# A change to a kernel

A Trainium2 kernel in raw Bass. Each change is traced through the code before it is run; then its result is given, and at the end why.

## The inputs

The reference program's inputs, by name, type and shape:

~~~text
x: float32 [3125, 256]
src: int32 [50000]
dst: int32 [50000]
edge_type_8: int32 [50000]
edge_weight: float32 [50000]
L0_gnn_weight: float32 [256, 256]
L0_gnn_attn_l: float32 [4, 64]
L0_gnn_attn_r: float32 [4, 64]
L0_ffn_W_fx: float32 [256, 512]
L0_ffn_b_fx: float32 [512]
L0_ffn_W_x: float32 [256, 512]
L0_ffn_b_x: float32 [512]
L0_ffn_W_slice: float32 [64, 64]
L0_ffn_b_slice: float32 [64]
L0_ffn_W_q: float32 [64, 64]
L0_ffn_W_k: float32 [64, 64]
L0_ffn_W_v: float32 [64, 64]
L0_ffn_W_out: float32 [512, 256]
L0_ffn_b_out: float32 [256]
L0_ffn_temperature: float32 [1, 8, 1, 1]
L1_gnn_W1: float32 [256, 128]
L1_gnn_b1: float32 [128]
L1_gnn_W2: float32 [128, 64]
L1_gnn_b2: float32 [64]
L1_gnn_W3: float32 [64, 128]
L1_gnn_b3: float32 [128]
L1_gnn_W4: float32 [128, 256]
L1_gnn_b4: float32 [256]
L1_ffn_gate_w: float32 [256, 16]
L1_ffn_gate_b: float32 [16]
L1_ffn_w1: float32 [16, 256, 512]
L1_ffn_b1: float32 [16, 512]
L1_ffn_w2: float32 [16, 512, 256]
L1_ffn_b2: float32 [16, 256]
L1_ffn_gamma: float32 [256]
L1_ffn_beta: float32 [256]
L2_gnn_ln6_g: float32 [256]
L2_gnn_ln6_b: float32 [256]
L2_gnn_W6: float32 [256, 256]
L2_gnn_b6: float32 [256]
L2_gnn_ln7_g: float32 [256]
L2_gnn_ln7_b: float32 [256]
L2_gnn_W7: float32 [256, 256]
L2_gnn_b7: float32 [256]
L2_gnn_Wp: float32 [256, 256]
L2_gnn_bp: float32 [256]
L2_ffn_sW1: float32 [256, 256]
L2_ffn_sb1: float32 [256]
L2_ffn_sW2: float32 [256, 128]
L2_ffn_sb2: float32 [128]
L2_ffn_sW3: float32 [128, 256]
L2_ffn_sb3: float32 [256]
L2_ffn_eW1: float32 [4, 256, 128]
L2_ffn_eb1: float32 [4, 128]
L2_ffn_eW2: float32 [4, 128, 64]
L2_ffn_eb2: float32 [4, 64]
L2_ffn_eW3: float32 [4, 64, 256]
L2_ffn_eb3: float32 [4, 256]
L2_ffn_gW: float32 [256, 4]
L2_ffn_gb: float32 [4]
L3_gnn_weight: float32 [8, 256, 256]
L3_gnn_bias: float32 [256]
L3_ffn_gate_w: float32 [256, 8]
L3_ffn_gate_b: float32 [8]
L3_ffn_w1: float32 [8, 256, 1024]
L3_ffn_b1: float32 [8, 1024]
L3_ffn_w2: float32 [8, 1024, 256]
L3_ffn_b2: float32 [8, 256]
~~~

## The kernel

This version passes the check below. Parts that the changes do not touch are left out, as marked.

~~~python
from contextlib import ExitStack, contextmanager
import concourse.bass as bass
from concourse import mybir
F32 = mybir.dt.float32
I32 = mybir.dt.int32
BF16 = mybir.dt.bfloat16
ALU = mybir.AluOpType
ACT = mybir.ActivationFunctionType
AX = mybir.AxisListType.X
N = 3125
T = 25
P = N // T
D = 256
K2 = D // 128
# ... lines 15 to 22 left out
EPS = 1e-5
# ... lines 24 to 46 left out
    _, values = nc.values_load_multi_w_load_instructions(
        kmap[0:1, bass.ds(at, n)], engines=(engine,), min_val=0, max_val=keys - 1,
        skip_runtime_bounds_check_because="counting_sort makes keys of 0..keys-1")
# ... lines 50 to 62 left out
    for engine in (g.block.sync, g.block.scalar, g.block.tensor, g.block.vector):
        engine(leave)
def bufs(nc, ctx, tag):
    def sb(name, shape, dt=F32):
        return ctx.enter_context(nc.sbuf_tensor(f"{tag}_{name}", shape, dt))
    def ps(name, shape, dt=F32):
        return ctx.enter_context(nc.psum_tensor(f"{tag}_{name}", shape, dt))
    def sem(name):
        return ctx.enter_context(nc.semaphore(f"{tag}_{name}"))
    return sb, ps, sem
def constants(nc, g):
    with ExitStack() as ctx:
        sb, ps, sem = bufs(nc, ctx, "const")
        filled, shaped = sem("filled"), sem("shaped")
        block = ctx.enter_context(stage(nc, g))
# ... lines 78 to 94 left out
        def _(dve):
            nc.vector.memset(g.ones[:, :], 1.0)
            nc.vector.memset(g.zeros[:, :], 0.0)
            nc.vector.memset(g.XN[96:128, :, :], 0.0)
def clear_semaphores(nc, g, wait=None):
# ... lines 100 to 102 left out
        def _(sp):
            if wait is not None:
                wait(sp)
            for first in (s for s in free if s - 1 not in free):
                last = next(s for s in range(first, free[-1] + 1) if s + 1 not in free)
                sp.sem_clear(range(first, last + 1))
    cleared = 4 * g.phase
    @g.block.gpsimd
    def _(pool):
        pool.wait_ge(g.phase_done, cleared)
class Norm:
    DVE_TILES = T // 2 + 1
    def __init__(self, nc, sb, sem, src, dst):
        self.nc, self.src, self.dst = nc, src, dst
        self.st = sb("st", [128, T, 6])
        self.mean, self.spread, self.var, self.std, self.rstd, self.shift = (
            sb(n, [128, T]) for n in ("mean", "spread", "var", "std", "rstd", "shift"))
        self.var_ready, self.std_ready, self.shift_ready, self.by_dve, self.by_act = (
            sem(n) for n in ("var_ready", "std_ready", "shift_ready", "by_dve", "by_act"))
    def start_dve(self, dve, taken=False):
        nc, st, mean, spread, var = self.nc, self.st, self.mean, self.spread, self.var
# ... lines 124 to 157 left out
def layer_norm(nc, g, tag, src, dst):
    with ExitStack() as ctx:
        sb, ps, sem = bufs(nc, ctx, tag)
        norm = Norm(nc, sb, sem, src, dst)
        block = ctx.enter_context(stage(nc, g))
        @block.vector
        def _(dve):
            norm.start_dve(dve)
            for t in range(norm.DVE_TILES):
                norm.tile_dve(t)
        @block.scalar
        def _(act):
            norm.start_act(act)
            for t in range(norm.DVE_TILES, T):
                norm.tile_act(t)
def linear(nc, g, tag, src, width, w_dram, bias_dram, nout, finish, prepare=None, turn=None, table=None,
# ... lines 174 to 176 left out
    SKEW, BANKS, PLACES = 2, 3, 4
    with ExitStack() as ctx:
        sb, ps, sem = bufs(nc, ctx, tag)
        in_sbuf = w_dram.shape[0] == 128 and len(w_dram.shape) == 3
        w = w_dram if in_sbuf else sb("w", [128, nk, nout])
        bias = sb("bias", [128, nout]) if bias_dram is not None else None
        function, scale_dram, shift_dram = turn or (ACT.Copy, None, None)
        columns = sb("columns", [128, 2, nk]) if turn else None
        xT = sb("xT", [128, PLACES, nk, P])
# ... lines 186 to 188 left out
        turned, turn_read, multiplied, put_away = (sem(m) for m in ("turned", "turn_read", "multiplied", "put_away"))
        stored = sem("stored")
        norm = Norm(nc, sb, sem, norm_of, src) if norm_of is not None else None
        block = ctx.enter_context(stage(nc, g))
# ... lines 193 to 241 left out
        def _(act):
# ... lines 243 to 246 left out
            for t in range(T):
# ... lines 248 to 252 left out
                if turn:
                    for k in range(nk):
                        last = nc.scalar.activation(xT[0:rows, t % PLACES, k, :], psT[0:rows, t % BANKS, k * P:(k + 1) * P], function,
                                                    bias=columns[0:rows, 1, k:k + 1],
# ... lines 257 to 275 left out
def counting_sort(nc, g, tag, key, p, keys, n, pos, hot, base=None, kmap=None, slots=0, tiles=None, beside=None, prepare=None):
    with ExitStack() as ctx:
        sb, ps, sem = bufs(nc, ctx, tag)
# ... lines 279 to 283 left out
        block = ctx.enter_context(stage(nc, g))
# ... lines 285 to 325 left out
        def _(pool):
            if beside is not None:
                pool.wait_ge(hot_made, 1)
                beside(pool)
        @block.tensor
        def _(pe):
            pe.wait_ge(counted, 1)
            nc.tensor.matmul(pE[0:p, 0:keys], g.tri[0:p, 0:p], total[0:p], start=True, stop=True)
            nc.tensor.matmul(pC[0:p, 0:keys], g.ones[0:p, 0:p], total[0:p], start=True,
                             stop=True).then_inc(summed, 1)
# ... lines 336 to 356 left out
    def _(pool):
        for w in range(NW):
            add_window(nc, g, pool, w, e)
        pool.wait_ge(g.counts_added, 16 * (EC + 1))
# ... lines 361 to 371 left out
def cells_of_edges(nc, g, ctx, src, dst, eweight, x_dram, XS):
    sb, ps, sem = bufs(nc, ctx, "edges")
# ... lines 374 to 380 left out
    cleared, loaded, blank, striped, x_loaded = (sem(m) for m in ("cleared", "loaded", "blank", "striped", "x_loaded"))
    ids_ready, ids_turned, digits_made, digits_stored = (
        sem(m) for m in ("ids_ready", "ids_turned", "digits_made", "digits_stored"))
# ... lines 384 to 387 left out
        psb, pps, _ = bufs(nc, passing, "cells")
# ... lines 389 to 428 left out
            def _(act):
                act.wait_ge(striped, 1)
                act.wait_ge(loaded, 96)
                for j in range(T):
                    if j == FIRST_FILLS:
                        act.wait_ge(digits_stored, 16 * DIGITS)
                    act.dma_start(g.count_cells[j * 128:(j + 1) * 128, :],
                                  e.stripe[:, MIDDLE - j * P:MIDDLE - j * P + N]).then_inc(g.counts_filled, 16)
            @block.tensor
            def _(pe):
                pe.wait_ge(ids_ready, 1)
                for c in range(ET // NT):
                    last = nc.tensor.transpose(pturn[0:NT, c, :], g.cell_id[:, c * NT:(c + 1) * NT], g.ident[:, :])
                last.then_inc(ids_turned, 1)
# ... lines 443 to 521 left out
class Earlier:
    RING, SCORES, SAME, BEHIND = 4, 2, 4, 2
    def __init__(self, nc, g, e, ctx):
        sb, ps, sem = bufs(nc, ctx, "same")
# ... lines 526 to 528 left out
        self.sums, self.away = sb("sums", [128, WT, PARTS]), sb("away", [128, WT])
        self.weight = sb("weight", [128, WT])
        self.later, self.ident, self.nothing = (sb(m, [128, 128], BF16) for m in ("later", "ident", "nothing"))
        self.scores = ps("scores", [128, self.SCORES, WT * 128])
        self.totals = ps("totals", [128, 2, 512])
        self.loaded = [sem(f"loaded{j}") for j in range(self.RING)]
# ... lines 535 to 537 left out
    def load(self, sp):
# ... lines 539 to 570 left out
        last = nc.tensor.matmul(self.scores[:, k % self.SCORES, n:n + 128], self.ident[:, :], self.later[:, :],
                                start=False, stop=True)
# ... lines 573 to 613 left out
def cells_and_degrees(nc, g, e):
    with ExitStack() as ctx:
        sb, ps, sem = bufs(nc, ctx, "deg")
# ... lines 617 to 624 left out
            def _(sp):
                same.load(sp)
# ... lines 627 to 654 left out
            def _(act):
                for k in range(ET):
                    same.compare(act, k)
# ... lines 658 to 694 left out
            def _(act):
                act.wait_ge(d1, 1)
                nc.scalar.activation(g.dinv1[0:P], g.dinv1[0:P], ACT.Sqrt).then_inc(d2, 1)
                nc.scalar.activation(g.dinv2[0:P], g.dinv2[0:P], ACT.Sqrt).then_inc(d2, 1)
# ... lines 699 to 708 left out
    def _(pool):
        for t in range(first * WT, min(last * WT, EC + 1)):
            add_weight(nc, g, pool, t)
        if last == NW:
            pool.wait_ge(g.weights_added, 16 * (EC + 1))
def aggregate(nc, g, tag, acc, table, width, weighted=False, field=0, loads=()):
    QUAD, BANKS = 4, 8
    with ExitStack() as ctx:
        sb, ps, sem = bufs(nc, ctx, tag)
# ... lines 718 to 723 left out
        before = [g.count(j, 16 * (ST // R)) - 16 * (ST // R) for j in range(R)]
        block = ctx.enter_context(stage(nc, g))
        @block.sync
        def _(sp):
            for load in loads:
                load(sp)
        @block.scalar
        def _(act):
            nc.scalar.copy(idx[:, :], g.slots[:, 0:ST, field]).then_inc(staged, 1)
# ... lines 733 to 779 left out
        block = ctx.enter_context(stage(nc, g))
        @block.sync
        def _(sp):
            sp.dma_start(dram.rearrange("(p t) d -> p t d", p=P), src[0:P, :, 0:width]).then_inc(stored, 16)
            sp.wait_ge(stored, value)
def layer0_gnn(nc, g, a, e, XS):
    with ExitStack() as ctx:
        sb, ps, sem = bufs(nc, ctx, "l0g")
# ... lines 788 to 795 left out
            def _(sp):
                sp.dma_start(w[:, :, 0:D], a["L0_gnn_weight"].rearrange("(k p) n -> p k n", p=128)).then_inc(w_loaded, 16)
                sp.dma_start(att[:, 0, :], a["L0_gnn_attn_l"].rearrange("h d -> (h d)").partition_broadcast(128)).then_inc(w_loaded, 16)
                sp.dma_start(att[:, 1, :], a["L0_gnn_attn_r"].rearrange("h d -> (h d)").partition_broadcast(128)).then_inc(w_loaded, 16)
            @block.vector
            def _(dve):
                dve.wait_ge(w_loaded, 48)
                for k, out in ((0, wl[:, :, :]), (1, w[:, :, D:D + 4])):
                    nc.vector.tensor_tensor(turned_att[:, :, :], w[:, :, 0:D], wide(att[:, k, :], 128, K2, D), ALU.mult)
                    dve.drain()
                    nc.vector.tensor_reduce(out, turned_att[:, :, :].rearrange("p k (h d) -> p k h d", h=4), AX, ALU.add)
                    dve.drain()
                dve.wait_ge(e.gathered, e.all_gathered)
        def put(dve, i, product, bias):
            return nc.vector.tensor_copy(row(XT, i), product)
# ... lines 811 to 848 left out
            def _(act):
                act.wait_ge(centred, 1)
                nc.scalar.activation(AL[0:P], AL[0:P], ACT.Exp).then_inc(powers, 1)
HEADS, GROUPS = 8, 64
C4 = HEADS * GROUPS // 128
def layer0_ffn(nc, g, a):
    with ExitStack() as ctx:
        sb, ps, sem = bufs(nc, ctx, "f0")
# ... lines 857 to 860 left out
        with ExitStack() as sub:
# ... lines 862 to 867 left out
            loaded, spread, made = sem1("loaded"), sem1("spread"), sem1("made")
            block = sub.enter_context(stage(nc, g))
            @block.sync
            def _(sp):
                sp.dma_start(wxT[:, :, :], a["L0_ffn_W_x"].rearrange("(h c) d -> c h d", c=64)).then_inc(loaded, 16)
                sp.dma_start(wsl[:, :], a["L0_ffn_W_slice"]).then_inc(loaded, 16)
                with nc.allow_non_contiguous_dma("a few hundred values"):
                    sp.dma_start(bx[:, :], a["L0_ffn_b_x"].rearrange("(h c) -> c h", c=64)).then_inc(loaded, 16)
                sp.dma_start(bsl[:, :], a["L0_ffn_b_slice"].partition_broadcast(128)).then_inc(loaded, 16)
                sp.dma_start(temp[:, :], a["L0_ffn_temperature"].rearrange("a h b c -> (a h b c)").partition_broadcast(128)).then_inc(loaded, 16)
                sp.wait_ge(loaded, 80)
# ... lines 879 to 907 left out
        def put(dve, i, product, bias):
            return nc.vector.tensor_tensor(row(SW, i), product, bxs[0:P, :], ALU.add)
# ... lines 910 to 934 left out
            def _(act):
                for c in range(T // G):
                    sw, _ = group(c)
                    act.wait_ge(centred, c + 1)
                    nc.scalar.activation(sw, sw, ACT.Exp).then_inc(powers, 1)
        with ExitStack() as sub:
            sb1, ps1, sem1 = bufs(nc, sub, "f0t")
            S = sb1("S", [128, C4, D + 1])
            with ExitStack() as inner:
                sb2, ps2, sem2 = bufs(nc, inner, "f0u")
# ... lines 945 to 949 left out
                def _(act):
                    for t in range(T):
                        if t >= G:
                            act.wait_ge(used, t - G + 1)
                        nc.scalar.copy(xs[0:P, t % G, :], SW[0:P, t, :]).then_inc(staged, 1)
# ... lines 955 to 969 left out
                def _(dve):
                    nc.vector.memset(xe[:, :, D:D + 1], 1.0)
                    for t in range(T):
                        if t >= G:
                            dve.wait_ge(used, t - G + 1)
                        nc.vector.tensor_copy(xe[0:P, t % G, 0:D], g.XN[0:P, t, :]).then_inc(staged_x, 1)
                    dve.wait_ge(opened, 1)
                    nc.vector.tensor_copy(S[:, :, :], pS[:, :, 0:D + 1])
# ... lines 978 to 983 left out
def slice_attention(nc, g, a, S, M):
    HG = HEADS * GROUPS
    with ExitStack() as ctx:
        sb, ps, sem = bufs(nc, ctx, "sa")
# ... lines 988 to 997 left out
        loaded, pe_done, dve_done, act_done, moved = (sem(m) for m in ("loaded", "pe_done", "dve_done", "act_done", "moved"))
        block = ctx.enter_context(stage(nc, g))
# ... lines 1000 to 1012 left out
        def _(dve):
            nc.vector.tensor_scalar(rn[:, :], S[:, :, D], 1e-5, None, ALU.add)
            dve.drain()
            nc.vector.reciprocal(rn[:, :], rn[:, :])
# ... lines 1017 to 1031 left out
            nc.vector.tensor_tensor(att[:, :, :], scores, deep(top[:, :], 64, HEADS, 64), ALU.subtract).then_inc(dve_done, 1)
# ... lines 1033 to 1035 left out
            nc.vector.reciprocal(top[:, :], top[:, :])
# ... lines 1037 to 1044 left out
        def _(act):
            act.wait_ge(dve_done, 5)
            nc.scalar.activation(att[:, :, :], att[:, :, :], ACT.Exp, scale=64 ** -0.5).then_inc(act_done, 1)
        @block.tensor
        def _(pe):
            pe.wait_ge(dve_done, 1)
            for c in range(C4):
                for kk in range(K2):
                    nc.tensor.transpose(pA[:, kk, c * 128:(c + 1) * 128], S[:, c, kk * 128:(kk + 1) * 128], g.ident[:, :])
                last = nc.tensor.transpose(pB[0:1, 0, c * 128:(c + 1) * 128], S[:, c, D:D + 1], g.ident[:, :])
# ... lines 1055 to 1076 left out
            for h in range(HEADS):
                last = nc.tensor.transpose(pB[0:64, 2, h * 64:(h + 1) * 64], att[:, h, :], g.ident[0:64, 0:64])
# ... lines 1079 to 1084 left out
def scaled(nc, out, factor):
    return lambda dve, t, product, bias: nc.vector.tensor_scalar(
        out[0:P, t, :], product, factor[0:P, t:t + 1], None, ALU.mult)
def layer1_table(nc, g, a):
    Z128 = g.XN[:, :, 0:128]
    linear(nc, g, "g1a", g.XN, D, a["L1_gnn_W1"], None, 128, scaled(nc, Z128, g.dinv1), norm_of=g.X)
EXPERT_LOADS = 4
# ... lines 1092 to 1114 stand in the diff
        block = ctx.enter_context(stage(nc, g))
        @block.sync
        def _(sp):
            for out, name in ((w2, "W2"), (w3, "W3"), (w4, "W4")):
# ... lines 1119 to 1124 stand in the diff
                if i >= BLOCKS:
                    sp.wait_ge(summed, i - BLOCKS + 1)
                j = i % T
                for c in range(0, N, PIECE):
                    sp.dma_start(blocks[:, i % BLOCKS, c:c + PIECE],
                                 g.count_cells[j * 128:(j + 1) * 128, c:c + PIECE]).then_inc(loaded[i % BLOCKS], 16)
        @block.tensor
        def _(pe):
            def turn(p, j):
                m = TURN[p] + j
                pe.wait_ge(u_ready, m + 1)
                if m >= 2:
                    pe.wait_ge(turn_read, m - 1)
                nc.tensor.transpose(psT[0:WIDTH[p], m % 2, 0:P], u[0:P, m % 2, 0:WIDTH[p]], g.ident[0:P, 0:P]).then_inc(turned, 1)
            def multiply(p, j):
                m = TURN[p] + j
                out, w, rows = {0: (64, w2, 128), 2: (128, w3, 64), 3: (D, w4, 128)}[p]
                pe.wait_ge(turn_read, m + 1)
                if m >= 2:
                    pe.wait_ge(made_read, m - 1)
                nc.tensor.matmul(psL[0:P, m % 2, 0:out], uT[0:rows, m % 2, :], w[0:rows, :], start=True, stop=True).then_inc(made, 1)
            pe.wait_ge(w_loaded, 16 * 7)
            for p in range(4):
                if p == 1:
                    pe.wait_ge(made_read, T)
                if p == 2:
# ... lines 1151 to 1157 stand in the diff
                        if i >= ACCS:
                            pe.wait_ge(acc_read, i - ACCS + 1)
                        for t in range(T):
                            last = nc.tensor.matmul(acc[0:P, i % ACCS, 0:128], blocks[0:P, i % BLOCKS, t * P:(t + 1) * P],
                                                    rhs[p][:, t, :], start=(t == 0), stop=(t == T - 1))
                        last.then_inc(summed, 1)
                        if i == sort.TOTALS + 6:
                            sort.sums_of_totals(pe)
# ... lines 1166 to 1177 stand in the diff
                        if m >= 2:
                            act.wait_ge(made, m - 1)
                        nc.scalar.activation(uT[0:WIDTH[p], m % 2, :], psT[0:WIDTH[p], m % 2, 0:P],
                                             ACT.Relu if p == 0 else ACT.Copy).then_inc(turn_read, 1)
                    if p == 0 and j >= 2:
                        m = j - 2
# ... lines 1184 to 1195 stand in the diff
                        if p in TURN and TURN[p] + j >= 2:
                            dve.wait_ge(turned, TURN[p] + j - 1)
                        dve.wait_ge(summed, i + 1)
                        if p == 1:
# ... lines 1200 to 1202 left out
                            nc.vector.tensor_scalar(H[2][:, j, :], tmp[0:P, :], 0.0, dinv, ALU.max, ALU.mult).then_inc(third_ready, 1)
                        else:
                            to = u[0:P, (TURN[p] + j) % 2, 0:WIDTH[p]]
                            if p == 0:
                                nc.vector.scalar_tensor_tensor(out=to, in0=part, scalar=dinv, in1=b1[0:P, :],
                                                               op0=ALU.mult, op1=ALU.add).then_inc(acc_read, 1)
# ... lines 1209 to 1215 stand in the diff
                        if p == 2:
                            nc.vector.tensor_tensor(tmp2[0:P, 0:128], psL[0:P, m % 2, 0:128], b3[0:P, :], ALU.add).then_inc(made_read, 1)
                            dve.drain()
                            nc.vector.tensor_scalar(H[3][:, j - 2, :], tmp2[0:P, 0:128], 0.0, dinv, ALU.max,
                                                    ALU.mult).then_inc(fourth_ready, 1)
                        else:
# ... lines 1222 to 1228 stand in the diff
AT_ONCE = 8
class EdgeSort:
    TOTALS, OFFSETS, RANKS, ROWS = 2, 9, 12, 39
    def __init__(self, nc, g, ctx):
        sb, ps, sem = bufs(nc, ctx, "sort")
        self.nc, self.g = nc, g
        self.rec, self.row = sb("rec", [128, ET, 4]), sb("row", [128, ET], I32)
# ... lines 1236 to 1242 stand in the diff
            sb(m, [128, ET]) for m in ("key", "pos", "pad", "tmp", "hot", "run", "one"))
        self.each = sb("each", [128, 5, ET], BF16)
# ... lines 1245 to 1251 stand in the diff
        load_edges(self.nc, g, "sort", sp, self.raw, (a["src"], a["dst"], a["edge_type_8"]), loaded)
        weight = a["edge_weight"]
        sp.dma_start(self.tmp[:, 0:EC], weight[0:128 * EC].rearrange("(p t) -> p t", p=128)).then_inc(loaded, 16)
        sp.dma_start(self.tmp[0:EREST, EC:EC + 1], weight[128 * EC:E].rearrange("(p t) -> p t", t=1)).then_inc(loaded, 16)
# ... lines 1256 to 1272 left out
    def sums_of_totals(self, pe):
        nc, g = self.nc, self.g
        pe.wait_ge(self.counted, 1)
        nc.tensor.matmul(self.sums[:, 0, 0:T], g.tri[:, :], self.total[:, :], start=True, stop=True)
        nc.tensor.matmul(self.sums[:, 1, 0:T], g.ones[:, 0:128], self.total[:, :], start=True, stop=True).then_inc(self.summed, 1)
# ... lines 1278 to 1283 left out
    def step(self, dve, i):
# ... lines 1285 to 1312 left out
        if i == self.OFFSETS:
            dve.wait_ge(self.summed, 1)
            nc.vector.tensor_scalar(off[:, :], self.sums[:, 0, 0:T], -1.0, None, ALU.add)
            nc.vector.tensor_scalar(nt[:, :], self.sums[:, 1, 0:T], 1.0 / 128, 63.5 / 128, ALU.mult, ALU.add)
# ... lines 1317 to 1320 left out
            nc.vector.tensor_tensor(starts[:, :], ends[:, :], nt[:, :], ALU.subtract)
# ... lines 1322 to 1371 left out
def layer2_gnn(nc, g, a, sort):
    layer_norm(nc, g, "g2n", g.X, g.XN)
    with ExitStack() as ctx:
        sb, ps, sem = bufs(nc, ctx, "g2")
        H6, H7 = sb("H6", [128, T, D]), sb("H7", [128, T, D])
        H = (H6, H7)
        linear(nc, g, "g2l6", H6, D, a["L2_gnn_W6"], None, D, scaled(nc, H6, g.dinv2), norm_of=g.XN,
               turn=(ACT.Identity, a["L2_gnn_ln6_g"], a["L2_gnn_ln6_b"]))
# ... lines 1380 to 1386 left out
        st, mv, ve, std, rstd = sb("st", [128, 6]), sb("mv", [128, 2]), sb("ve", [128, 1]), sb("std", [128, 1]), sb("rstd", [128, 1])
        acc, psT, psL = ps("acc", [128, 3, 512]), ps("psT", [128, 2, 512]), ps("psL", [128, 2, 512])
        loaded = [sem(f"loaded{j}") for j in range(BLOCKS)]
        w_loaded, summed, acc_read, u_ready, turned, turn_read = (
            sem(m) for m in ("w_loaded", "summed", "acc_read", "u_ready", "turned", "turn_read"))
        made, made_read, var_ready, std_ready = (sem(m) for m in ("made", "made_read", "var_ready", "std_ready"))
        block = ctx.enter_context(stage(nc, g))
        @block.sync
        def _(sp):
            for out, name in ((w7, "W7"), (wp, "Wp")):
                sp.dma_start(out[:, :, :], a["L2_gnn_" + name].rearrange("(k p) n -> p k n", p=128)).then_inc(w_loaded, 16)
            for out, name in ((b6, "b6"), (b7, "b7"), (bp, "bp")):
                sp.dma_start(out[:, :], a["L2_gnn_" + name].partition_broadcast(128)).then_inc(w_loaded, 16)
# ... lines 1400 to 1411 left out
        def _(pe):
            def turn(p, j):
                m = p * T + j
                pe.wait_ge(u_ready, m + 1)
                if m >= 2:
                    pe.wait_ge(turn_read, m - 1)
                for k in range(K2):
                    last = nc.tensor.transpose(psT[:, m % 2, k * P:(k + 1) * P], u[0:P, m % 2, k * 128:(k + 1) * 128], g.ident[0:P, 0:P])
                last.then_inc(turned, 1)
            def multiply(p, j):
# ... lines 1422 to 1448 left out
        def _(act):
            act.wait_ge(w_loaded, 16 * 7)
            for p in range(2):
                for j in range(T + 2):
# ... lines 1453 to 1455 left out
                    if 1 <= j <= T:
# ... lines 1457 to 1460 left out
                        for k in range(K2):
                            if p == 0:
                                last = nc.scalar.activation(uT[:, m % 2, k, :], psT[:, m % 2, k * P:(k + 1) * P], ACT.Identity,
                                                            bias=columns[:, 1, k:k + 1], scale=columns[:, 0, k:k + 1])
# ... lines 1465 to 1473 left out
        def _(dve):
            dve.wait_ge(w_loaded, 16 * 7)
            for p in range(2):
                for j in range(T + 2):
                    if j < T:
# ... lines 1479 to 1488 left out
                        if p == 0:
# ... lines 1490 to 1494 left out
                            nc.vector.tensor_scalar(ve[0:P, :], mv[0:P, 1:2], EPS, None, ALU.add).then_inc(var_ready, 1)
                            dve.wait_ge(std_ready, j + 1)
# ... lines 1497 to 1500 left out
                    if p == 1 and j >= 2:
                        m = T + j - 2
                        dve.wait_ge(made, m + 1)
# ... lines 1504 to 1507 left out
def layer3_table(nc, g, a, sort):
    layer_norm(nc, g, "g3n", g.X, g.XN)
    NR = a["L3_gnn_weight"].shape[0]
    NC = NR * D // 512
    with ExitStack() as ctx:
        sb, ps, sem = bufs(nc, ctx, "g3")
        w = sb("w", [128, K2, NR, D])
        bias = sb("bias", [128, D])
        xs, xT, ys = sb("xs", [128, G, D]), sb("xT", [128, G, K2, P]), sb("ys", [128, G, NR * D])
        psT, psO = ps("psT", [128, 3, 512]), ps("psO", [128, NC, 512])
        w_loaded, b_loaded, staged, turned, turn_read = (sem(m) for m in ("w_loaded", "b_loaded", "staged", "turned", "turn_read"))
        multiplied, put_away, turn = sem("multiplied"), sem("put_away"), sem("turn")
        stored = [sem(f"stored{j}") for j in range(G)]
        relations = g.relations.rearrange("(p t r) d -> t p (r d)", r=NR, p=P)
        block = ctx.enter_context(stage(nc, g))
        @block.sync
        def _(sp):
            for k in range(K2):
                sp.dma_start(w[:, k, :, :], a["L3_gnn_weight"][:, k * 128:(k + 1) * 128, :].rearrange("r p n -> p r n")).then_inc(w_loaded, 16)
            sp.dma_start(bias[:, :], a["L3_gnn_bias"].partition_broadcast(128)).then_inc(b_loaded, 16)
            sp.wait_ge(sort.scattered, 16 * ET)
            sp.dma_start(g.slots[:, 0:ST, :], g.slots_dram[0:128 * ST, :].rearrange(
                "(p t) f -> p t f", p=128)).then_inc(g.slots_back, 16)
            with sp.Fori(0, T // G) as i:
                for j in range(G):
                    sp.wait_ge(put_away, (i * G + j + 2) * NC)
# ... lines 1534 to 1540 left out
        def _(pe):
            pe.wait_ge(w_loaded, 16 * K2)
            with pe.Fori(0, T // G) as i:
                for j in range(G):
                    pe.wait_ge(staged, i * G + j + 1)
                    pe.wait_ge(turn_read, i * G + j + 1)
# ... lines 1547 to 1549 left out
                    last.then_inc(turned, 1)
                for j in range(G):
                    pe.wait_ge(turn_read, i * G + j + 3)
                    for c in range(NC):
                        pe.wait_ge(put_away, (i * G + j) * NC + c + 1)
# ... lines 1555 to 1560 left out
        def _(act):
            act.sem_inc(turned, G)
            act.sem_inc(turn_read, 2)
            with act.Fori(0, T // G) as i:
                for j in range(G):
                    act.wait_ge(turned, i * G + j + 1)
                    nc.scalar.copy(xs[0:P, j, :], row(g.XN, i * G + j)).then_inc(staged, 1)
                for j in range(G):
                    act.wait_ge(turned, i * G + j + 1 + G)
                    nc.scalar.copy(xT[:, j, :, :], psT[:, j % 3, 0:K2 * P].rearrange("p (k r) -> p k r", k=K2)).then_inc(turn_read, 1)
        @block.vector
        def _(dve):
            dve.sem_inc(put_away, NC)
# ... lines 1574 to 1576 left out
            nc.vector.tensor_tensor(g.X[0:P], g.X[0:P], wide(bias[0:P, :], P, T, D), ALU.add)
            with dve.Fori(0, T // G) as i:
                for j in range(G):
                    dve.wait_ge(stored[j], (i + 1) * 32)
                    for c in range(NC):
                        dve.wait_ge(multiplied, (i * G + j) * NC + c + 1)
                        nc.vector.tensor_copy(ys[0:P, j, c * 512:(c + 1) * 512], psO[0:P, c, :]).then_inc(put_away, 1)
def route(nc, g, tag, logits, n, first, softmax_first=False, hot=None, weight=None):
    with ExitStack() as ctx:
        sb, ps, sem = bufs(nc, ctx, tag)
# ... lines 1587 to 1590 left out
        block = ctx.enter_context(stage(nc, g))
        iota = wide(g.iota[0:P, 0:n], P, T, n)
        L = logits[0:P]
        @block.vector
        def _(dve):
            if softmax_first:
                nc.vector.tensor_reduce(top[0:P, 0], L, AX, ALU.max)
                dve.drain()
                nc.vector.tensor_tensor(L, L, deep(top[0:P, 0], P, T, n), ALU.subtract).then_inc(centred, 1)
# ... lines 1600 to 1602 left out
                nc.vector.reciprocal(top[0:P, 0], top[0:P, 0])
# ... lines 1604 to 1620 left out
            nc.vector.tensor_tensor(weight[0:P, :, 1], top[0:P, 1], top[0:P, 0], ALU.subtract).then_inc(centred, 1)
            dve.wait_ge(powers, 2 if softmax_first else 1)
            nc.vector.tensor_scalar(weight[0:P, :, 0], weight[0:P, :, 1], 1.0, None, ALU.add)
            dve.drain()
            nc.vector.reciprocal(weight[0:P, :, 0], weight[0:P, :, 0])
            dve.drain()
            nc.vector.tensor_tensor(weight[0:P, :, 1], weight[0:P, :, 1], weight[0:P, :, 0], ALU.mult)
        @block.scalar
        def _(act):
            if softmax_first:
                act.wait_ge(centred, 1)
                nc.scalar.activation(L, L, ACT.Exp).then_inc(powers, 1)
            act.wait_ge(centred, 2 if softmax_first else 1)
            nc.scalar.activation(weight[0:P, :, 1], weight[0:P, :, 1], ACT.Exp).then_inc(powers, 1)
def gate(nc, g, tag, w, b, n, out, more_loads=()):
# ... lines 1636 to 1642 stand in the diff
    AHEAD, CUT = 4, 5
# ... lines 1644 to 1666 stand in the diff
                sp.dma_start(g.table256.rearrange("(p t) d -> p t d", p=P)[lo:hi], g.XN[lo:hi]).then_inc(kept, 16)
        route(nc, g, "f1r", logits, NE, chosen, weight=weight)
        with ExitStack() as sub:
            sb1, ps1, sem1 = bufs(nc, sub, "f1s")
# ... lines 1671 to 1676 left out
            counting_sort(nc, g, "f1c", chosen[:, :, :].rearrange("p t k -> p (t k)"), P, NE, 2 * T, posf, hot,
# ... lines 1678 to 1682 left out
            block = sub.enter_context(stage(nc, g))
# ... lines 1684 to 1718 left out
            def _(pe):
                for c in range(CUT):
                    pe.wait_ge(slots_hot, c + 1)
                    for m in range(2 * T // CUT):
                        k = c * (2 * T // CUT) + m
                        last = nc.tensor.matmul(inverse[:, 0:SLOTS], slot[0:P, c, m, :], tile[0:P, k, :],
                                                start=(k == 0), stop=(k == 2 * T - 1))
                last.then_inc(listed, 1)
            @block.sync
            def _(sp):
                sp.wait_ge(kept, 32)
        with ExitStack() as sub:
            sb1, ps1, sem1 = bufs(nc, sub, "f1e")
# ... lines 1732 to 1735 left out
            xT, hT = sb1("xT", [128, 2, D]), sb1("hT", [128, 2, F])
# ... lines 1737 to 1767 left out
            def _(sp):
# ... lines 1769 to 1771 left out
                def load_bias(e, j):
                    sp.dma_start(b[:, j, :], a["L1_ffn_b2"][bass.ds(e, 1), :].rearrange("a n -> (a n)")
                                 .partition_broadcast(128)).then_inc(b_loaded[j], 16)
# ... lines 1775 to 1856 left out
        with ExitStack() as sub:
# ... lines 1858 to 1862 left out
            norm = Norm(nc, sb1, sem1, g.XN, g.XN)
            with stage(nc, g) as block:
                @block.sync
                def _(sp):
                    for c in range(C):
                        for lo, hi in STRIPS:
                            sp.dma_start(Y[lo:hi, c * G:(c + 1) * G], moe[lo:hi, c * G:(c + 1) * G]).then_inc(back[c], 16)
# ... lines 1870 to 1890 left out
                def _(act):
                    norm.start_act(act)
                    for t in range(T):
                        norm.tile_act(t)
def layer2_ffn(nc, g, a):
    NE, _, H1 = a["L2_ffn_eW1"].shape
    H2 = a["L2_ffn_eW2"].shape[2]
    with ExitStack() as ctx:
        sb, ps, sem = bufs(nc, ctx, "f2")
        logits, chosen, weight = sb("logits", [128, T, NE]), sb("chosen", [128, T, 2]), sb("weight", [128, T, 2])
# ... lines 1901 to 1905 left out
        loaded = sem("loaded")
# ... lines 1907 to 1928 left out
            def _(dve):
                nc.vector.tensor_tensor(hot[0:P], hot[0:P], weight[0:P].rearrange("p t (k a) -> p t k a", a=1)
                                        .broadcast_to([P, T, 2, NE]), ALU.mult)
                dve.drain()
                nc.vector.tensor_tensor(coef[0:P], hot[0:P, :, 0, :], hot[0:P, :, 1, :], ALU.add)
        GROUPS_ = ((0, 3), (3, 2))
        WIDE = 3 * P
        xs, xT = sb("xs", [128, G, D]), sb("xT", [128, K2, G * P])
# ... lines 1937 to 1940 left out
        set1, staged, turned, turn_read = (sem(m) for m in ("set1", "staged", "turned", "turn_read"))
        made, put_away, outs, outs_read = (sem(m) for m in ("made", "put_away", "outs", "outs_read"))
        NH = 2 + NE + 1 + NE
        block = ctx.enter_context(stage(nc, g))
# ... lines 1945 to 2026 left out
def layer3_ffn(nc, g, a):
    NE, _, F = a["L3_ffn_w1"].shape
    KF = F // 128
    C = -(-(5 * N) // (4 * NE))
    CS = 4
    with ExitStack() as ctx:
        sb, ps, sem = bufs(nc, ctx, "f3")
        logits = sb("logits", [128, T, NE])
        low = sb("low", [128, T, NE])
        best, total, pos, kept = (sb(m, [128, T]) for m in ("best", "total", "pos", "kept"))
        w1, w2 = sb("w1", [128, 2, K2, F]), sb("w2", [128, 2, KF, D])
        b1, b2 = sb("b1", [128, NE, KF]), sb("b2", [128, 2, D])
        b_loaded, loaded = sem("b_loaded"), [sem(f"loaded{j}") for j in range(2)]
# ... lines 2040 to 2063 left out
        def _(sp):
            for lo, hi in STRIPS:
                sp.dma_start(rows[lo:hi, :, 0:D], g.XN[lo:hi]).then_inc(kept_norms, 16)
# ... lines 2067 to 2086 left out
            def _(act):
                act.wait_ge(centred, 1)
                nc.scalar.activation(L, L, ACT.Exp).then_inc(powers, 1)
# ... lines 2090 to 2106 left out
            def _(sp):
                sp.wait_ge(kept_rows, 16 * 5)
                sp.wait_ge(kept_norms, 32)
# ... lines 2110 to 2153 left out
            def _(pe):
                n = T // G
                for t in range(T):
                    if t % n == 0:
                        pe.wait_ge(tiles_hot, t // n + 1)
                    last = nc.tensor.matmul(inverse[:, 0:2 * TILES], slot[0:P, t, :], tile[0:P, t].rearrange("p k n -> p (k n)"),
                                            start=(t == 0), stop=(t == T - 1))
                last.then_inc(listed, 1)
        with ExitStack() as sub:
            sb1, ps1, sem1 = bufs(nc, sub, "f3e")
            xs, xT = sb1("xs", [128, 2, CS, 2 * D]), sb1("xT", [128, K2, CS * 128])
# ... lines 2165 to 2174 left out
            def _(sp):
                for e in range(NE - 2):
                    sp.wait_ge(used, e + 1)
                    load_expert(sp, bass.ds(e + 2, 1), e % 2)
                for j in range(2):
                    sp.wait_ge(stored[j], y_there[NE - 2 + j])
# ... lines 2181 to 2230 left out
            def _(act):
                act.wait_ge(b_loaded, 16 * NE)
                for e in range(NE):
                    for k in range(K2):
# ... lines 2235 to 2237 left out
                        nc.scalar.copy(xT[:, k, :], pT[:, k, :]).then_inc(x_read, 1)
                    for f in range(KF):
# ... lines 2240 to 2242 left out
                        nc.scalar.activation(hT[:, f, :], pH[:, f % 2, :], ACT.Relu, bias=b1[:, e, f:f + 1]).then_inc(h_read, 1)
# ... lines 2244 to 2271 left out
def build(nc, a, out):
    with ExitStack() as ctx:
        def sb(name, shape, dt=F32):
            return ctx.enter_context(nc.sbuf_tensor(name, shape, dt))
# ... lines 2276 to 2278 left out
        g.X = sb("X", [128, T, D])
        g.XN = sb("XN", [128, T, D])
        g.ident = sb("ident", [128, 128])
# ... lines 2282 to 2289 left out
        asb, _, _ = bufs(nc, ctx, "added")
        g.cell_row, g.cell_weight = asb("row", [128, ET], I32), asb("weight", [128, ET])
        cells = ExitStack()
        csb, _, _ = bufs(nc, cells, "cells")
# ... lines 2294 to 2308 left out
        g.block, g.phase = None, 0
# ... lines 2310 to 2316 left out
        g.block = ctx.enter_context(nc.Block())
        with ExitStack() as early:
            XS = early.enter_context(nc.sbuf_tensor("XS", [128, T, D], F32))
            edges = cells_of_edges(nc, g, early, a["src"], a["dst"], a["edge_weight"], a["x"], XS)
# ... lines 2321 to 2324 left out
        clear_semaphores(nc, g, lambda sp: sp.wait_ge(g.counts_added, 16 * (EC + 1)))
        g.out = out
        cells.close()
        with ExitStack() as sorted_edges:
# ... lines 2329 to 2339 stand in the diff
                layer3_table(nc, g, a, sort)
            clear_semaphores(nc, g)
            layer3_ffn(nc, g, a)
TURNED = ("L0_ffn_W_x", "L2_gnn_W6", "L2_gnn_W7", "L2_gnn_Wp", "L3_gnn_weight")
# ... lines 2344 to 2358 left out
~~~

## The check

Each version is built for the chip and then run in the instruction-level simulator with its race detector on. The run must end, and the outputs must be finite and agree with the reference within bounds. A version can fail by a data race, a semaphore race, a deadlock, NaN or inf, wrong values, a read of memory that it has not written, or a refusal by the build. The simulator fills memory that was never written with NaN and refuses most reads of bytes that still belong to an earlier tile. The race detector takes semaphore waits and drains, with what follows from them, as order. Queue order serves between TensorE's matmuls and transposes, except in the row-tile case below; on another engine it does not order a compute instruction's write after an earlier compute instruction's read, whatever the distance. It also counts as data races, when nothing orders them, two engines on one PSUM bank and 32-partition quadrant, reads included; two matmuls from different row tiles of one tiling mode into one bank and quadrant; and two Pool instructions in which different Q7 cores both read or both write the same 16 partitions, the cores being counted from each operand's start partition. A wait on an engine's compute instruction covers its earlier compute instructions. Most reads of SBUF or PSUM bytes last written under another tensor's name are refused, padding included.

## Change 1, to the kernel above

~~~diff
--- before.py
+++ after.py
@@ -1092,23 +1092,26 @@
 EARLY_WINDOWS = 40
 BLOCKS = 5
 PIECE = N // 5
-def layer1_gnn(nc, g, a, sort):
-    H = [g.XN[0:P, :, 0:128], g.XN[0:P, :, 128:192], g.XN[0:P, :, 192:256], g.XN[0:P, :, 0:128]]
+def layer1_gnn(nc, g, a, sort, gating):
     WIDTH = (128, 64, 64, 128)
     TURN = {0: 0, 2: T, 3: 2 * T}
     ACCS = 3
     with ExitStack() as ctx:
         sb, ps, sem = bufs(nc, ctx, "g1")
         blocks = sb("blocks", [128, BLOCKS, N])
+        H4 = sb("H4", [128, T, 128])
+        H = [g.XN[0:P, :, 0:128], g.XN[0:P, :, 128:192], g.XN[0:P, :, 192:256], H4[0:P]]
         u, uT = sb("u", [128, 2, 128]), sb("uT", [128, 2, P])
         w2, w3, w4 = sb("w2", [128, 64]), sb("w3", [64, 128]), sb("w4", [128, D])
         b1, b2, b3, b4 = sb("b1", [128, 128]), sb("b2", [128, 64]), sb("b3", [128, 128]), sb("b4", [128, D])
         tmp, tmp2 = sb("tmp", [128, 64]), sb("tmp2", [128, D])
-        rhs = [g.XN[0:P, :, 0:128], g.XN[0:P, :, 64:192], g.XN[0:P, :, 128:256], g.XN[0:P, :, 0:128]]
+        rhs = [g.XN[0:P, :, 0:128], g.XN[0:P, :, 64:192], g.XN[0:P, :, 128:256], H4[0:P]]
         sums = [slice(0, 128), slice(64, 128), slice(64, 128), slice(0, 128)]
         acc, psT, psL = ps("acc", [128, ACCS, 512]), ps("psT", [128, 2, 512]), ps("psL", [128, 2, 512])
         loaded = [sem(f"loaded{j}") for j in range(BLOCKS)]
-        sort.rooms(ctx)
+        shared = ps("shared", [128, 512])
+        gating.bank = shared
+        sort.rooms(ctx, shared[:, 384:512].rearrange("p (k n) -> p k n", k=2))
         w_loaded, summed, acc_read, u_ready, turned, turn_read = (
             sem(m) for m in ("w_loaded", "summed", "acc_read", "u_ready", "turned", "turn_read"))
         made, made_read, third_ready, fourth_ready = (sem(m) for m in ("made", "made_read", "third_ready", "fourth_ready"))
@@ -1119,6 +1122,7 @@
                 sp.dma_start(out[:, :], a["L1_gnn_" + name]).then_inc(w_loaded, 16)
             for out, name in ((b1, "b1"), (b2, "b2"), (b3, "b3"), (b4, "b4")):
                 sp.dma_start(out[:, :], a["L1_gnn_" + name].partition_broadcast(128)).then_inc(w_loaded, 16)
+            gating.load(sp)
             for i in range(4 * T):
                 if i == BLOCKS:
                     sort.load(sp, a)
@@ -1151,7 +1155,7 @@
                     pe.wait_ge(third_ready, T)
                 if p == 3:
                     pe.wait_ge(fourth_ready, T)
-                for j in range(T + 2):
+                for j in range(T + 2 + 2 * (p == 3)):
                     if j < T:
                         i = p * T + j
                         pe.wait_ge(loaded[i % BLOCKS], 16 * (N // PIECE) * (i // BLOCKS + 1))
@@ -1166,12 +1170,16 @@
                     if p in TURN:
                         if 1 <= j <= T:
                             turn(p, j - 1)
-                        if 2 <= j:
+                        if 2 <= j < T + 2:
                             multiply(p, j - 2)
+                    if p == 3 and 3 <= j < T + 3:
+                        gating.turn(pe, j - 3)
+                    if p == 3 and 4 <= j:
+                        gating.multiply(pe, j - 4)
         @block.scalar
         def _(act):
             for p in TURN:
-                for j in range(1, T + 2):
+                for j in range(1, T + 2 + (p == 3)):
                     if j <= T:
                         m = TURN[p] + j - 1
                         act.wait_ge(turned, m + 1)
@@ -1184,12 +1192,16 @@
                         act.wait_ge(made, m + 1)
                         nc.scalar.activation(H[1][:, m, :], psL[0:P, m % 2, 0:64], ACT.Copy,
                                              scale=g.dinv1[0:P, m:m + 1]).then_inc(made_read, 1)
+                    if p == 3 and 2 <= j < T + 2:
+                        gating.root(act, j - 2)
+                    if p == 3 and 3 <= j:
+                        gating.copy(act, j - 3)
         @block.vector
         def _(dve):
             sort.clear(dve)
             dve.wait_ge(w_loaded, 16 * 7)
             for p in range(4):
-                for j in range(T + 2):
+                for j in range(T + 2 + 2 * (p == 3)):
                     if j < T:
                         i = p * T + j
                         part, dinv = acc[0:P, i % ACCS, sums[p]], g.dinv1[0:P, j:j + 1]
@@ -1209,7 +1221,7 @@
                             else:
                                 nc.vector.tensor_scalar(to, part, dinv, None, ALU.mult).then_inc(acc_read, 1)
                             dve.drain().then_inc(u_ready, 1)
-                    if p >= 2 and j >= 2:
+                    if p >= 2 and 2 <= j < T + 2:
                         m = TURN[p] + j - 2
                         dinv = g.dinv1[0:P, j - 2:j - 1]
                         dve.wait_ge(made, m + 1)
@@ -1222,7 +1234,11 @@
                             nc.vector.tensor_tensor(tmp2[0:P, :], psL[0:P, m % 2, 0:D], b4[0:P, :], ALU.add).then_inc(made_read, 1)
                             dve.drain()
                             nc.vector.tensor_tensor(g.X[0:P, j - 2, :], tmp2[0:P, :], g.X[0:P, j - 2, :], ALU.add)
+                            dve.drain()
+                            gating.norm(dve, j - 2)
                         dve.drain()
+                    if p == 3 and j >= 4:
+                        gating.put(dve, j - 4)
                     if j < T:
                         sort.step(dve, i)
                         dve.drain()
@@ -1236,7 +1252,7 @@
         self.cleared, self.loaded, self.blank, self.filled, self.counted, self.summed, self.placed = (
             sem(m) for m in ("cleared", "loaded", "blank", "filled", "counted", "summed", "placed"))
         self.scattered = g.scattered
-    def rooms(self, sub):
+    def rooms(self, sub, bank):
         sb, ps, _ = bufs(self.nc, sub, "sort")
         self.raw = sb("raw", [128, 3, ET], I32)
         self.key, self.pos, self.pad, self.tmp, self.hot, self.run, self.one = (
@@ -1245,7 +1261,7 @@
         self.tiles, self.padrow = sb("tiles", [1, ST]), sb("padrow", [128, 1])
         self.total, self.nt, self.ends, self.starts, self.off = (
             sb(m, [128, T]) for m in ("total", "nt", "ends", "starts", "off"))
-        self.sums = ps("sums", [128, 2, 64])
+        self.sums = bank
     def load(self, sp, a):
         g, loaded = self.g, self.loaded
         sp.wait_ge(self.cleared, 3)
@@ -1636,7 +1652,64 @@
     def put(dve, i, product, bias):
         return nc.vector.tensor_tensor(row(out, i), product, bias[0:P, :], ALU.add)
     linear(nc, g, tag, g.XN, D, w, b, n, put, norm_of=g.X, more_loads=more_loads)
-def layer1_ffn(nc, g, a):
+class TileGate:
+    def __init__(self, nc, g, ctx, tag, w_dram, b_dram, n):
+        sb, ps, sem = bufs(nc, ctx, tag)
+        self.nc, self.g, self.n, self.w_dram, self.b_dram = nc, g, n, w_dram, b_dram
+        self.logits = sb("logits", [128, T, n])
+        self.w, self.bias, self.xT = sb("w", [128, K2, n]), sb("bias", [128, n]), sb("xT", [128, K2, P])
+        self.st, self.mv, self.ve, self.std, self.rstd = (
+            sb(m, [128, k]) for m, k in (("st", 6), ("mv", 2), ("ve", 1), ("std", 1), ("rstd", 1)))
+        self.loaded, self.var_ready, self.std_ready, self.normed, self.turned, self.turn_read, self.made, self.put_away = (
+            sem(m) for m in ("loaded", "var_ready", "std_ready", "normed", "turned", "turn_read", "made", "put_away"))
+    def load(self, sp):
+        sp.dma_start(self.w[:, :, :], self.w_dram.rearrange("(k p) n -> p k n", p=128)).then_inc(self.loaded, 16)
+        sp.dma_start(self.bias[:, :], self.b_dram.partition_broadcast(128)).then_inc(self.loaded, 16)
+    def norm(self, dve, t):
+        nc, x = self.nc, self.g.X[0:P, t, :]
+        nc.vector.bn_stats(self.st[0:P, :], x)
+        dve.drain()
+        nc.vector.bn_aggr(self.mv[0:P, :], self.st[0:P, :])
+        dve.drain()
+        nc.vector.tensor_scalar(self.ve[0:P, :], self.mv[0:P, 1:2], EPS, None, ALU.add).then_inc(self.var_ready, 1)
+        dve.wait_ge(self.std_ready, t + 1)
+        nc.vector.reciprocal(self.rstd[0:P, :], self.std[0:P, :])
+        dve.drain()
+        nc.vector.tensor_scalar(self.g.XN[0:P, t, :], x, self.mv[0:P, 0:1], self.rstd[0:P, :],
+                                ALU.subtract, ALU.mult).then_inc(self.normed, 1)
+    def root(self, act, t):
+        act.wait_ge(self.var_ready, t + 1)
+        self.nc.scalar.activation(self.std[0:P], self.ve[0:P], ACT.Sqrt).then_inc(self.std_ready, 1)
+    def turn(self, pe, t):
+        nc, g = self.nc, self.g
+        pe.wait_ge(self.normed, t + 1)
+        if t:
+            pe.wait_ge(self.turn_read, t)
+        for k in range(K2):
+            last = nc.tensor.transpose(self.bank[:, k * P:(k + 1) * P], g.XN[0:P, t, k * 128:(k + 1) * 128], g.ident[0:P, 0:P])
+        last.then_inc(self.turned, 1)
+    def copy(self, act, t):
+        act.wait_ge(self.turned, t + 1)
+        if t:
+            act.wait_ge(self.made, t)
+        self.nc.scalar.copy(self.xT[:, :, :], self.bank[:, 0:K2 * P].rearrange("p (k r) -> p k r", k=K2)).then_inc(self.turn_read, 1)
+    def multiply(self, pe, t):
+        pe.wait_ge(self.turn_read, t + 1)
+        if t:
+            pe.wait_ge(self.put_away, t)
+        else:
+            pe.wait_ge(self.loaded, 32)
+        for k in range(K2):
+            last = self.nc.tensor.matmul(self.bank[0:P, 256:256 + self.n], self.xT[:, k, :], self.w[:, k, :],
+                                         start=(k == 0), stop=(k == K2 - 1))
+        last.then_inc(self.made, 1)
+    def put(self, dve, t):
+        if t == 0:
+            dve.wait_ge(self.loaded, 32)
+        dve.wait_ge(self.made, t + 1)
+        self.nc.vector.tensor_tensor(self.logits[0:P, t, :], self.bank[0:P, 256:256 + self.n], self.bias[0:P, :],
+                                     ALU.add).then_inc(self.put_away, 1)
+def layer1_ffn(nc, g, a, gating):
     NE, _, F = a["L1_ffn_w1"].shape
     KF = F // 128
     SLOTS = (2 * N + NE * 127) // 128
@@ -1644,23 +1717,21 @@
     assert SLOTS % AHEAD == 0
     with ExitStack() as ctx:
         sb, ps, sem = bufs(nc, ctx, "f1")
-        logits, chosen, weight = sb("logits", [128, T, NE]), sb("chosen", [128, T, 2]), sb("weight", [128, T, 2])
+        logits, chosen, weight = gating.logits, sb("chosen", [128, T, 2]), sb("weight", [128, T, 2])
         posf = sb("posf", [128, 2 * T])
         to, node = sb("to", [128, SLOTS], I32), sb("node", [128, SLOTS], I32)
         kmap = sb("kmap", [1, SLOTS + AHEAD], I32)
         b1, b1_loaded = sb("b1", [128, NE, KF]), sem("b1_loaded")
         gamma, beta, affine_loaded = sb("gamma", [128, D]), sb("beta", [128, D]), sem("affine_loaded")
-        def load_experts(sp):
+        kept = sem("kept")
+        @g.block.sync
+        def _(sp):
             with nc.allow_non_contiguous_dma("a bias per column of the hidden layer"):
                 sp.dma_start(b1[:, :, :], a["L1_ffn_b1"].rearrange("e (f p) -> p e f", p=128)).then_inc(b1_loaded, 16)
             n = NE // EXPERT_LOADS
             for c in range(EXPERT_LOADS):
                 sp.dma_start(g.w2[:, :].rearrange("p (c k n) -> p c k n", c=EXPERT_LOADS, n=D)[:, c],
                              a["L1_ffn_w2"][c * n:(c + 1) * n].rearrange("e (k p) n -> p (e k) n", p=128)).then_inc(g.w_loaded, 16)
-        gate(nc, g, "f1g", a["L1_ffn_gate_w"], a["L1_ffn_gate_b"], NE, logits, more_loads=[load_experts])
-        kept = sem("kept")
-        @g.block.sync
-        def _(sp):
             for out, name in ((beta, "beta"), (gamma, "gamma")):
                 sp.dma_start(out[:, :], a["L1_ffn_" + name].partition_broadcast(128)).then_inc(affine_loaded, 16)
             for lo, hi in STRIPS:
@@ -2329,11 +2400,12 @@
             g.slots = sorted_edges.enter_context(nc.sbuf_tensor("slots", [128, ST + R // 2, 4], F32))
             with ExitStack() as keep:
                 sort = EdgeSort(nc, g, keep)
-                layer1_gnn(nc, g, a, sort)
                 with ExitStack() as early:
                     NE, _, F = a["L1_ffn_w1"].shape
+                    gating = TileGate(nc, g, early, "f1g", a["L1_ffn_gate_w"], a["L1_ffn_gate_b"], NE)
+                    layer1_gnn(nc, g, a, sort, gating)
                     g.w2 = early.enter_context(nc.sbuf_tensor("w2", [128, NE * F // 128 * D], F32))
-                    layer1_ffn(nc, g, a)
+                    layer1_ffn(nc, g, a, gating)
                 clear_semaphores(nc, g)
                 layer2_gnn(nc, g, a, sort)
                 layer2_ffn(nc, g, a)
~~~

### Trace

1. The diff, hunk by hunk.
- `layer1_gnn`: `H[3]` and `rhs[3]` move from `g.XN[0:P, :, 0:128]` to a new SBUF tensor `H4`. A new PSUM tensor `shared` [128, 512] becomes `gating.bank`, and its columns 384:512 go to `sort.rooms`.
- SP: `gating.load` adds two DMAs on the gate's `loaded`.
- PE, pass 3: j runs to T+3, with `gating.turn(j-3)` and `gating.multiply(j-4)`.
- ACT, pass 3: j runs to T+2, with `root(j-2)` and `copy(j-3)`.
- DVE, pass 3: a drain, `norm(j-2)`, then `put(j-4)`.
- `rooms`: `self.sums` is the view of `shared`.
- `TileGate`: new SBUF tensors and eight semaphores. It writes `g.XN[0:P, t, :]` and uses `bank` columns 0:250 and 256:256+n.
- `layer1_ffn`: the `gate` stage goes, `logits` is `gating.logits`, and the expert loads join the SP block with `kept`.
- `build`: `TileGate` is made in `early`, before `layer1_gnn`.

2. PSUM space. `acc` takes 3 banks, `psT` 2, `psL` 2 and `shared` 1 (512 fp32 = 2 KiB), 8 of 8. `shared` replaces `sums` [128, 2, 64], so it fits. The regions are 0:250 (K2·P = 2·125), 256:256+n and 384:512. They are disjoint in columns for n up to 128, but they lie in one bank, and every access spans all four quadrants (128 or 125 partitions).

3. SBUF space. `H4` adds 25·128·4 = 12,800 bytes per partition. The gate adds `xT` at 1,000 bytes, plus `logits`, `w` and `bias`, which scale with NE. `g.w2` is allocated after `layer1_gnn` returns. The other allocations of `build` are left out, so no total can be formed.

4. Is `H4` written before it is read? DVE writes `H[3][:, j - 2, :]` in pass 2 for tiles 0..24 with `.then_inc(fourth_ready, 1)`. PE runs `pe.wait_ge(fourth_ready, T)` at p == 3. All 25 tiles, rows 0:125, are written under the name `H4` before the first matmul reads them.

5. May `norm` overwrite `g.XN`? Pass 2 matmuls read `g.XN[0:P, :, 128:256]`, and pass 3 reads only `H4`. DVE waits for `summed` ≥ i+1 on every trip, so by pass 3 it has waited on all matmuls of passes 0 to 2. ACT's pass 0 writes to `H[1]` reach PE through `made_read` ≥ T at p == 1, and DVE through `summed`. That chain orders the new writes.

6. The norm chain. `norm(t)` follows `dve.drain()` after the write of `g.X[0:P, j - 2, :]`.
- `ve` is written with `var_ready`, and ACT's `root(t)` waits for t+1.
- DVE waits for `std_ready` ≥ t+1 before the reciprocal. That wait also orders the next write of `ve` after ACT's read.
- ACT's write of `std` for t+1 follows `var_ready` t+2, raised after the reciprocal of t and a drain.
- The trailing `dve.drain()` separates the reads of `mv` and `rstd` from the next tile's writes.
- The operands are SBUF, start at partition 0 and are fp32.

No access in this chain is left unordered.

7. Deadlock? The order per trip j in pass 3 is:
- PE: sum j, turn(j-1), multiply(j-2), gate turn(j-3), gate multiply(j-4).
- ACT: uT copy(j-1), root(j-2), copy(j-3).
- DVE: sum read j, norm(j-2), put(j-4).

Take j = 10.
- Gate turn(7) needs `normed` ≥ 8, from DVE trip 9, and `turn_read` ≥ 7, from copy(6) on ACT trip 9.
- Gate multiply(6) needs `turn_read` ≥ 7, also from ACT trip 9, and `put_away` ≥ 6, from put(5) on DVE trip 9.
- copy(7) needs `turned` ≥ 8, from PE trip 10, and `made` ≥ 7, from multiply(6) on PE trip 10.
- put(6) needs `made` ≥ 7, from PE trip 10.

PE's gate steps wait only on earlier trips. DVE's wait on root(8) needs ACT's uT copy(9), which needs PE turn(9) of trip 10, ahead of the gate steps. At the end, PE and DVE reach j = 28 (tile 24) and ACT reaches j = 27 (copy 24), and each count ends at 25. No cycle forms.

8. `xT` has one slot. copy(t) waits for `made` ≥ t, so multiply(t-1) has read it. multiply(t) waits for `turn_read` ≥ t+1. The single slot is safe in both directions.

9. The bank `shared`, engine against engine. The Trainium skill, "PSUM — Partial Sum Buffer", states that two different engines on one bank and quadrant collide even on disjoint columns, reads against reads included. The check counts that as a data race. The accessors are turn (PE write), multiply (PE write), copy (ACT read) and put (DVE read).
- turn(0), j = 3, then copy(0) through `turned`. Ordered.
- PE trip 4: turn(1) waits for `turn_read` ≥ 1, and multiply(0) follows in TensorE queue order. Both come after copy(0).
- ACT trip 4: copy(1) waits `act.wait_ge(self.turned, t + 1)` = 2 and `act.wait_ge(self.made, t)` = 1, so it comes after both PE writes.
- DVE trip 4: put(0) waits `dve.wait_ge(self.made, t + 1)` = 1 and reads `bank[0:P, 256:256 + n]`.

Are copy(1) and put(0) ordered? Both are released by multiply(0) raising `made` to 1. DVE's last wait on ACT before put(0) is `std_ready` ≥ 3, for root(2). ACT issues root(2) before copy(1) on trip 4, so that wait does not cover copy(1). ACT's last wait on DVE before copy(1) is `var_ready` ≥ 3, raised in norm(2), before put(0). `copy` never waits on `put_away` and `put` never waits on `turn_read`. The PE writes behind `made` ≥ 1 waited on `turn_read` ≥ 1 only, which is copy(0). ScalarE reading columns 0:250 on partitions 0:128 and VectorE reading columns from 256 on partitions 0:125 therefore share all four quadrants of one bank with no order. The pair copy(t+1), put(t) repeats for t = 0..23.

10. A second pair. turn(2) on PE trip 5 waits for `normed` ≥ 3 (norm(2), before put(0) on DVE trip 4) and `turn_read` ≥ 2. The wait `put_away` ≥ 1 stands only in multiply(1), after turn(2). The other printed PE waits of trip 5 on DVE before it are `acc_read` ≥ 78, `u_ready` for tile 4 and `made_read` from multiply's `m - 1`, all raised before put(0). So a PE write can also meet put(0) in the bank.

11. Written bits. turn(t+1) precedes multiply(t), whose two matmuls start with `start=(k == 0)` and run back to back, so the accumulation is not cut. The sort uses columns 384:512 around i = 8 and 9 in pass 0, and DVE's read there lies ahead of `normed`, which turn(0) waits on. Those uses are long finished.

12. `layer1_ffn`. The removed `gate` stage carried the order between the gate's writes and the SP reads of `g.XN`. The order now rests on `stage`, whose lines are left out, as is the order of the `g.w2` and `b1` loads after the freed tensors. `logits` lives in `early` and is fully written for rows 0:P.

13. Weighing. The PSUM allocation fits, no deadlock appears, and the values would be formed correctly. The missing order of step 9 depends on no timing, since no wait or drain links copy(1) and put(0), so the detector should meet it at j = 4 of pass 3. The pair of step 10 follows directly. An SBUF refusal at build cannot be excluded from the printed lines but is not shown by them. The forecast is a data race, a PSUM bank conflict on `shared`.

Verdict before the run: it fails with a data race (chance of passing: 4 in 100).

### Result

The version failed with a data race.

~~~text
PsumBankConflict: PSUM bank conflict (core 0): DVE READ(g1_shared) and the earlier Activation READ(g1_shared) both use PSUM bank 7, partitions 0-31, and nothing orders them: the earlier instruction is Activation instruction #712 and engine DVE is only synchronized with Activation instructions through #711.
Prior Instruction I-15614 : ACT TensorCopy wait:S[f1g_made]>=1 out=[dt.float32@f1g_xT_set:[[250, 128], [1, 250]]] in=[dt.float32@g1_shared_set:[[512, 128], [1, 250]]]  update:S[f1g_turn_read]++1
Current Instruction I-16680 : DVE TensorTensor wait:S[f1g_made]>=1 out=[dt.float32@f1g_logits_set:[[400, 125], [1, 16]]] in=[dt.float32@g1_shared_set+256:[[512, 125], [1, 16]], dt.float32@f1g_bias_set:[[16, 125], [1, 16]]] op=AluOpType.add  update:S[f1g_put_away]++1
~~~

## Trying a fix

Step 9 found this: the DVE READ is `put(0)`, the earlier Activation READ is `copy(1)`, #712, both released by `f1g_made` at 1. Waits on `turn_read` in `put` and on `put_away` in `turn` order this pair and step 10's while keeping the shared bank.

~~~diff
--- before.py
+++ after.py
@@ -1686,4 +1686,6 @@
         if t:
             pe.wait_ge(self.turn_read, t)
+        if t >= 2:
+            pe.wait_ge(self.put_away, t - 1)
         for k in range(K2):
             last = nc.tensor.transpose(self.bank[:, k * P:(k + 1) * P], g.XN[0:P, t, k * 128:(k + 1) * 128], g.ident[0:P, 0:P])
@@ -1708,4 +1710,5 @@
             dve.wait_ge(self.loaded, 32)
         dve.wait_ge(self.made, t + 1)
+        dve.wait_ge(self.turn_read, min(t + 2, T))
         self.nc.vector.tensor_tensor(self.logits[0:P, t, :], self.bank[0:P, 256:256 + self.n], self.bias[0:P, :],
                                      ALU.add).then_inc(self.put_away, 1)
~~~

`put(t)` now follows `copy(t+1)`, and `turn(t+2)` follows `put(t)`, so the bank's accesses form one chain. The waits of `copy(t+1)` need only PE work of the same trip, `root(t+2)` ahead of it needs `norm(t+2)`, which DVE issues before `put(t)`, and `turn` needs the previous DVE trip, so no cycle forms; the last count is 25. No memory is added. The main risk is a later fault in `layer1_ffn`, whose order rests on left-out stage lines. Chance of passing: 84 in 100.

The patched version passed the check.

The patched version passed and was not run on a chip. Both waits together order every pair of accesses to `shared` by two engines, so the patch cures the fault. Given up are two overlaps inside that bank: `put(t)` with `copy(t+1)`, and `turn(t+2)` with `put(t)`. `turn(t+1)` still precedes `multiply(t)`. No run tested either wait alone, so the need for the one in `turn` rests on the code. The forecast's doubt about `layer1_ffn` rested on left-out lines, and the pass removes it for this check.

## Why change 1 failed

The rule that decides the case comes from the Trainium skill, "PSUM — Partial Sum Buffer": two engines that access one bank and quadrant at the same time collide, read against read and on disjoint columns too. Before the change the gate was a `linear` call with its own stage after `layer1_gnn`, and the sort kept its sums in a PSUM tensor of its own.

On a chip. It could go wrong too (not run): by that page, two such reads that overlap in time raise `PSUM_COLLISION` and mostly return wrong data.

The trace in hindsight. The forecast was right, and step 9 decided it: the pair it named is the one that the run reported. The gate's n is 16, inside step 2's bound of 128. The run reached the simulator, which settles the space doubt of step 3. Step 10's pair was not reported, as the run stopped first; the patched version orders it by the wait on `put_away` in `turn`. Steps 5 and 11 rested partly on left-out lines (DVE's pass 1 read, `step`), and step 12 on `stage`; the patch changes none of those lines, and the patched version passed with them.

To carry over. When a change packs two regions into one PSUM bank and pipelines tiles across them, list every engine that touches the bank and find a wait chain for each pair of accesses by two engines that share a quadrant of it, reads included. Two readers on different engines released by the same semaphore value are ordered after the producer, but that value alone does not order them against each other.
